# A change to a kernel

A Trainium2 kernel in raw Bass. Each change is traced through the code before it is run; then its result is given, and at the end why.

## The inputs

From the reference program:

~~~python
kernel_name = 'mk_conv_seq_d2_conv_nchw512_9f2b76'
~~~

The reference program's inputs, by name, type and shape:

~~~text
x: float32 [8, 512, 128, 128]
L0_conv_w_down: float32 [256, 2, 3, 3]
L0_conv_w_conv: float32 [8, 2]
L0_conv_w_up: float32 [512]
L1_conv_Wq: float32 [64, 512]
L1_conv_Wk: float32 [64, 512]
L1_conv_Wv: float32 [512, 512]
L1_conv_out_bias: float32 [1, 512, 1]
L1_conv_gamma: float32 [1]
~~~

## The kernel

This version passes the check below. Parts that the changes do not touch are left out, as marked.

~~~python
import concourse.bass as bass
from concourse import mybir
from contextlib import ExitStack
F32 = mybir.dt.float32
ALU = mybir.AluOpType
ACT = mybir.ActivationFunctionType
AX = mybir.AxisListType
B, C, H, W = 8, 512, 128, 128
P = 128
T, S = 2, 2
TS = T * S
HD, WD = H // 2, W // 2
POS = HD * WD
NT = POS // P
K, N = 8, 2
ITERS = 10
EPS = 1e-6
UV, LOW = 64, 8
HW = H * W
BN = B * N
# ... lines 21 to 25 left out
CONST_AT, CONST_N = {}, 0
# ... lines 27 to 30 left out
    def __init__(self, eng, sem, start=0):
        self.eng, self.sem, self.n = eng, sem, start
    def link(self, ins):
        self.n = self.n + 1
        ins.then_inc(self.sem, 1)
        self.eng.wait_ge(self.sem, self.n)
FREE = 1
def start_free(eng, sems):
    for sem in sems:
        eng.sem_inc(sem, FREE)
# ... lines 41 to 51 left out
    def sb(self, name, shape):
        return self.ctx.enter_context(self.nc.sbuf_tensor(f"{self.name}_{name}", shape, F32))
    def ps(self, name, shape):
        return self.ctx.enter_context(self.nc.psum_tensor(f"{self.name}_{name}", shape, F32))
    def sem(self, name):
        self.sems.append(self.nc.alloc_semaphore(f"{self.name}_{name}"))
        return self.sems[-1]
# ... lines 59 to 65 left out
SLOTS = 4
# ... lines 67 to 71 left out
def first_pass(nc, x, w_down, p_cols, consts, cst, p_sb, xd, xps):
    xv = x.rearrange("b (t g s) h w -> (b t) g s (h w)", t=T, s=S)
    with Scope(nc, "first") as sc:
        xt = [sc.sb(f"x{c}", [P, S, ROWS1 + 1, W]) for c in range(CH1)]
        wd = sc.sb("wd", [P, T, S * 9])
        acc = [sc.sb(f"acc{i}", [P, OUT1, WD]) for i in range(CH1)]
# ... lines 78 to 84 stand in the diff
        started = sc.sem("started")
        tapped = [sc.sem(f"tapped{c}") for c in range(2)]
# ... lines 87 to 91 left out
        multiplied = [sc.sem(f"multiplied{i}") for i in range(SLOTS)]
        freq_done, freq_read = sc.sem("freq_done"), sc.sem("freq_read")
        ident = cst[:, CONST_AT["ident"]]
        quads = CH1 * QUADS
        with nc.Block() as block:
            @block.sync
# ... lines 98 to 104 stand in the diff
                        sp.wait_ge(chunk_free[c], i + FREE)
                        above = 1 if c == 0 else 0
                        sp.dma_start(xt[c][:, :, above:, :].rearrange("g s h w -> g s (h w)"),
                                     xv[i, :, :, (c * ROWS1 - 1 + above) * W:(c + 1) * ROWS1 * W]
                                     ).then_inc(x_in[c], 16)
            @block.gpsimd
# ... lines 111 to 116 stand in the diff
                        pool.dma_start(xd.rearrange("b t g n -> (b t) g n")[i, :, c * OUT1 * WD:(c + 1) * OUT1 * WD],
                                       acc[c][:, :, :].rearrange("g h w -> g (h w)")).then_inc(xd_out[c], 16)
                        pool.wait_ge(xd_out[c], i * 16 + 16)
                        pool.sem_inc(stored[c], 1)
            @block.vector
            def _(dve):
                dve.wait_ge(top_zero, 1)
                start_free(dve, chunk_free)
                with dve.Fori(0, B) as b:
                    for t in range(T):
                        for c0 in range(0, CH1, 2):
                            i = b * T + t
                            base = (i * (CH1 // 2) + c0 // 2) * TAPS_LEFT
                            for n, (s, dh, dw) in enumerate(TAPS[1:]):
                                for c in (c0, c0 + 1):
                                    if n == 0:
                                        dve.wait_ge(x_in[c], i * 16 + 16)
# ... lines 134 to 138 left out
                                    nc.vector.scalar_tensor_tensor(
                                        out=acc[c][:, :, left:], in0=tap_window(xt[c], (s, dh, dw), OUT1),
                                        scalar=wd[:, t, k:k + 1], in1=acc[c][:, :, left:],
                                        op0=ALU.mult, op1=ALU.add).then_inc(tapped[c % 2], 1)
                            for c in (c0, c0 + 1):
                                dve.wait_ge(tapped[c % 2], base + TAPS_LEFT)
                                dve.sem_inc(chunk_free[c], 1)
# ... lines 146 to 152 stand in the diff
                with act.Fori(0, B) as b:
                    for t in range(T):
                        i = b * T + t
                        for q in range(quads):
                            slot, c = q % SLOTS, q // QUADS
                            if q % QUADS == 0:
                                act.wait_ge(x_in[c], i * 16 + 16)
                                act.wait_ge(stored[c], i + FREE)
                                nc.scalar.activation(acc[c][:, :, :], tap_window(xt[c], TAPS[0], OUT1), ACT.Copy,
                                                     scale=wd[:, t, first_tap:first_tap + 1]).then_inc(started, 1)
                            act.wait_ge(transposed, i * quads + q + 1)
                            act.wait_ge(multiplied[slot], i * (quads // SLOTS) + q // SLOTS + FREE)
                            nc.scalar.activation(xT[slot][:, :, :], tp[slot][:, :, :],
                                                 ACT.Copy).then_inc(copied[slot], 1)
                        act.wait_ge(freq_done, i + 1)
                        for s in range(S):
                            nc.scalar.activation(xps[:, i, s, :], freq_ps[s][:, 0:UV], ACT.Copy
# ... lines 170 to 176 stand in the diff
                    for t in range(T):
                        i = b * T + t
                        def transpose(q):
                            c, s, r = q // QUADS, q % QUADS // (QUADS // 2), q % (QUADS // 2) * 4
                            slot = q % SLOTS
                            if q % QUADS == 0:
                                pe.wait_ge(x_in[c], i * 16 + 16)
                            pe.wait_ge(copied[slot], i * (quads // SLOTS) + q // SLOTS + FREE)
                            for n in range(4):
                                last = nc.tensor.transpose(tp[slot][:, n, :], xt[c][:, s, 1 + r + n, :], ident)
                            last.then_inc(transposed, 1)
                        def multiply(q):
# ... lines 189 to 193 left out
                            for n in range(4):
                                row = c * ROWS1 + r + n
                                last = nc.tensor.matmul(freq_ps[s][:, 0:UV], xT[slot][:, n, :], p_sb[:, row, :],
                                                        start=row == 0, stop=row == H - 1)
                            last.then_inc(multiplied[slot], 1)
                        for q in range(quads + 2):
                            if q < quads:
                                transpose(q)
                                if q % QUADS == QUADS - 1:
                                    pe.wait_ge(transposed, i * quads + q + 1)
                                    pe.sem_inc(pe_read[q // QUADS], 1)
                            if q >= 2:
# ... lines 206 to 212 stand in the diff
        gram = sc.sb("gram", [P, T, T * P])
        square = sc.sb("square", [P, POS])
# ... lines 215 to 221 left out
        tp = [sc.ps(f"tp{i}", [P, 4, P]) for i in range(2)]
        gram_ps = [sc.ps(f"gram{t}", [P, 512]) for t in range(T)]
        dot_ps = sc.ps("dot", [P, 512])
# ... lines 225 to 230 stand in the diff
        dots, prods, c2s, labelled, counted, moved, chain_sem = (
            sc.sem(n) for n in ("dots", "prods", "c2s", "labelled", "counted", "moved", "chain"))
        replicated, rep_t, rep_copied = sc.sem("replicated"), sc.sem("rep_t"), sc.sem("rep_copied")
        ident, ones = cst[:, CONST_AT["ident"]], cst[:, CONST_AT["ones"]]
        groups = NT // 2
        with nc.Block() as block:
            @block.sync
# ... lines 238 to 243 stand in the diff
                for t in range(T):
                    dve.wait_ge(data_in[t], 16)
# ... lines 246 to 253 left out
                nc.vector.tensor_copy(wt[:, :, :].rearrange("p t k -> p (t k)"),
                                      cst[:, CONST_AT["pick0"]]).then_inc(moved, 1)
# ... lines 256 to 258 left out
                per = 13
                with dve.Fori(0, ITERS + 1) as i:
                    ch = Chain(dve, chain_sem, i * per + first)
# ... lines 262 to 290 left out
                    dve.sem_inc(moved, 1)
# ... lines 292 to 295 left out
            def _(act):
# ... lines 297 to 302 left out
                for n in range(groups):
                    act.wait_ge(transposed, n + 1)
                    nc.scalar.activation(xsT[:, 2 * n:2 * n + 2, :, :].rearrange("p a t g -> p (a t) g"),
                                         tp[n % 2][:, :, :], ACT.Copy).then_inc(copied, 1)
                for t in range(T):
                    act.wait_ge(gram_made, t + 1)
                    nc.scalar.activation(gram[:, t, :], gram_ps[t][:, 0:T * P], ACT.Copy).then_inc(gram_copied, 1)
                for t in range(T):
                    act.wait_ge(rep_t, t + 1)
                    nc.scalar.activation(oh_t[:, t, :], tp[t][:, 0, :], ACT.Copy).then_inc(rep_copied, 1)
                act.wait_ge(rep_copied, T)
            @block.tensor
            def _(pe):
# ... lines 316 to 347 left out
                for t in range(T):
                    pe.wait_ge(replicated, t + 1)
                    nc.tensor.transpose(tp[t][:, 0, :], rep[:, t, :, :].rearrange("p a k -> p (a k)"),
                                        ident).then_inc(rep_t, 1)
MEAN_CHUNKS = POS // 512
MEAN_LEAD = MEAN_CHUNKS + 1
def average_pass(nc, cst, q_cols, xd, ohn, ft, xpu):
    with Scope(nc, "average") as sc:
# ... lines 356 to 359 left out
        tp = [sc.ps(f"tp{i}", [P, 4, P]) for i in range(SLOTS)]
        mean_ps = [sc.ps(f"mean{a}", [P, 512]) for a in range(2)]
        freq_ps = [sc.ps(f"freq{a}", [P, T, UV]) for a in range(2)]
        const_in = sc.sem("const_in")
# ... lines 364 to 368 left out
        multiplied = [sc.sem(f"multiplied{i}") for i in range(SLOTS)]
        ident = cst[:, CONST_AT["ident"]]
        per = NT // 4
# ... lines 372 to 375 left out
        with nc.Block() as block:
            @block.sync
            def _(sp):
                sp.dma_start(q_sb[:, :, :], q_cols.rearrange("p (n k) -> p n k", k=UV)).then_inc(const_in, 16)
                with sp.Fori(0, B // 2) as h:
                    for a in range(2):
                        sp.wait_ge(mean_made, (h * 2 + a) * MEAN_CHUNKS + MEAN_LEAD - MEAN_CHUNKS)
                        for t in range(T):
                            sp.dma_start(dbuf[a][t][:, :], xd[h * 2 + a, t, :, :]).then_inc(d_in[a][t], 16)
            @block.tensor
            def _(pe):
                start_free(pe, multiplied)
                pe.sem_inc(mean_made, MEAN_LEAD)
                pe.wait_ge(const_in, 16)
                with pe.Fori(0, B // 2) as h:
                    for a in range(2):
                        b = h * 2 + a
                        d = dbuf[a]
                        def transpose(q):
                            t, n0, slot = q // per, q % per * 4, q % SLOTS
                            if q % per == 0:
                                pe.wait_ge(d_in[a][t], h * 16 + 16)
                            pe.wait_ge(copied[slot], b * turns + q // SLOTS + FREE)
                            for n in range(4):
                                last = nc.tensor.transpose(tp[slot][:, n, :], d[t][:, (n0 + n) * P:(n0 + n + 1) * P],
                                                           ident)
                            last.then_inc(transposed, 1)
                        def multiply(q):
# ... lines 404 to 410 left out
                            last.then_inc(multiplied[slot], 1)
# ... lines 412 to 428 left out
            def _(act):
                start_free(act, [*freq_read, *copied])
                with act.Fori(0, B // 2) as h:
                    for a in range(2):
                        b = h * 2 + a
                        for q in range(quads):
                            slot = q % SLOTS
                            act.wait_ge(transposed, b * quads + q + 1)
                            act.wait_ge(multiplied[slot], b * turns + q // SLOTS + FREE)
                            nc.scalar.activation(dT[slot][:, :, :], tp[slot][:, :, :], ACT.Copy
                                                 ).then_inc(copied[slot], 1)
                        act.wait_ge(multiplied[SLOTS - 1], b * turns + turns + FREE)
                        nc.scalar.activation(xpu[:, :, :].rearrange("p (b t) k -> p b t k", t=T)[:, b, :, :],
                                             freq_ps[a][:, :, :], ACT.Copy).then_inc(freq_read[a], 1)
            @block.vector
            def _(dve):
# ... lines 445 to 447 left out
                own = cst[:, CONST_AT["own_rows"]].rearrange("p (b c) -> p b c", b=B)
                with dve.Fori(0, B // 2) as h:
                    for a in range(2):
                        b = h * 2 + a
                        dve.wait_ge(mean_made, b * MEAN_CHUNKS + MEAN_LEAD - MEAN_CHUNKS)
                        nc.vector.tensor_tensor(placed[a][:, :, :, :],
                                                ohn[:, :, :].unsqueeze(2).broadcast_to([P, T, 2 * B, K]),
                                                own[:, b, :].unsqueeze(1).unsqueeze(3).broadcast_to([P, T, 2 * B, K]),
                                                ALU.mult).then_inc(placed_made, 1)
                        for r in range(MEAN_CHUNKS):
                            dve.wait_ge(mean_made, b * MEAN_CHUNKS + r + 1 + MEAN_LEAD)
# ... lines 459 to 464 stand in the diff
        wu = sc.sb("wu", [P, T, S])
        part = sc.sb("part", [P, UV])
# ... lines 467 to 471 left out
        ranked = sc.sb("ranked", [K, B * 2, K])
        wp = sc.sb("wp", [P, N])
# ... lines 474 to 479 stand in the diff
        c0, c1, box0, box1, ya, yb, ye, y = (sc.sb(n, [P, 1]) for n in ("c0", "c1", "box0", "box1", "ya", "yb",
                                                                      "ye", "y"))
        low = sc.sb("low", [P, B * T, UV])
        ymat, one_gate = sc.sb("ymat", [P, B]), sc.sb("one_gate", [P, T, B])
        tp = [sc.ps(f"tp{i}", [P, 4, P]) for i in range(2)]
        a_ps, b_ps, l_ps, m_ps, n_ps, c_ps = (sc.ps(n, [P, 512]) for n in ("a", "b", "l", "m", "n", "c"))
        const_in, chain_sem = sc.sem("const_in"), sc.sem("chain")
        squared, spread_sum, spread_made, order_made, picked = (
            sc.sem(n) for n in ("squared", "spread_sum", "spread_made", "order_made", "picked"))
        transposed, copied, means, params, weights, logs, logged, terms, scores, shifted, exped, resps, moments, \
# ... lines 490 to 495 stand in the diff
            return cst[:, CONST_AT[name]]
        groups = NT // 4
        with nc.Block() as block:
            @block.sync
            def _(sp):
                sp.dma_start(wc[:, :], w_conv).then_inc(const_in, 16)
                sp.dma_start(wu[:, :, :], w_up.rearrange("(t g s) -> g t s", t=T, s=S)).then_inc(const_in, 16)
            def parameters(pe, i):
                pe.wait_ge(ready, i + 1)
                nc.tensor.matmul(a_ps[:, 0:BN], k("sel_mu"), ms[:, :], start=True, stop=True)
                nc.tensor.matmul(b_ps[:, 0:BN], k("sel_ex"), ms[:, :], start=True, stop=True).then_inc(means, 1)
# ... lines 507 to 513 left out
            def _(pe):
                pe.wait_ge(const_in, 32)
                for n in range(groups):
# ... lines 517 to 519 left out
                    for j in range(4):
                        last = nc.tensor.transpose(tp[n % 2][:, j, :], ft[:, 4 * n + j, :], k("ident"))
                    last.then_inc(transposed, 1)
                pe.wait_ge(spread_sum, 1)
                nc.tensor.matmul(m_ps[:, 0:P], k("ones"), diag[:, :], start=True, stop=True).then_inc(spread_made, 1)
# ... lines 525 to 527 left out
                with pe.Fori(0, ITERS) as i:
                    parameters(pe, i)
# ... lines 530 to 543 stand in the diff
                pe.wait_ge(y_made, 1)
                for t in range(T):
                    last = nc.tensor.matmul(l_ps[:, t * B:(t + 1) * B], oh_t[:, t, :], ymat[:, :],
# ... lines 547 to 549 left out
            def _(act):
                for n in range(groups):
                    act.wait_ge(transposed, n + 1)
                    nc.scalar.activation(feat[:, 4 * n:4 * n + 4, :], tp[n % 2][:, :, :], ACT.Copy
                                         ).then_inc(copied, 1)
                with act.Fori(0, ITERS) as i:
# ... lines 556 to 561 stand in the diff
                nc.scalar.activation(ye[:, :], yb[:, :], ACT.Exp, scale=-1.0).then_inc(sig, 1)
            @block.vector
            def _(dve):
                ch = Chain(dve, chain_sem)
                dve.wait_ge(const_in, 32)
                def row_sum(out):
                    ch.link(nc.vector.tensor_reduce(
                        part[:, :], ft[:, :, :].rearrange("p n (a c) -> p (n a) c", a=2), AX.X, ALU.add))
                    ch.link(nc.vector.tensor_reduce(out, part[:, :], AX.X, ALU.add))
                row_sum(mean_c[:, :])
                ch.link(nc.vector.tensor_scalar(mean_c[:, :], mean_c[:, :], 1.0 / POS, None, ALU.mult))
                ch.link(nc.vector.tensor_scalar(ft[:, :, :], ft[:, :, :], mean_c[:, 0:1], None, ALU.subtract))
# ... lines 574 to 580 left out
                ch.link(nc.vector.tensor_scalar(diag[:, :], k("ident"), square_c[:, 0:1], None, ALU.mult))
                dve.sem_inc(spread_sum, 1)
# ... lines 583 to 593 left out
                ch.link(nc.vector.tensor_tensor(less[:, :, :], less[:, :, :], order[:, :, :], ALU.add))
                ch.link(nc.vector.tensor_reduce(rank[:, :], less[:, :, :], AX.X, ALU.add))
                ch.link(nc.vector.tensor_scalar(ranked[:, :, :],
                                                rank[0:K, :].unsqueeze(1).broadcast_to([K, B * 2, K]),
                                                cst[0:K, CONST_AT["rank"]], None, ALU.is_equal))
                dve.sem_inc(order_made, 1)
                dve.wait_ge(picked, 1)
                ch.link(nc.vector.tensor_copy(wp[:, :], c_ps[:, 0:N]))
                msv = ms[:, :].rearrange("p (b n) -> p b n", n=N)
                for n, (tile, pos) in enumerate(((0, 0), (NT - 1, P - 1))):
# ... lines 604 to 613 stand in the diff
                    dve.sem_inc(params, 1)
                    ch.link(nc.vector.reciprocal(iv[:, :], var[:, :]))
# ... lines 616 to 623 stand in the diff
                    ch.link(nc.vector.tensor_tensor(term[:, :], quad[:, :], k("mask_term"), ALU.mult))
                    dve.sem_inc(terms, 1)
                    dve.wait_ge(logs, i + 1)
                    dve.wait_ge(logged, i + 1)
                    ch.link(nc.vector.scalar_tensor_tensor(out=cs[:, :], in0=lnw[:, :], scalar=-0.5 * K * LOG2PI,
                                                           in1=c_ps[:, 0:BN], op0=ALU.add, op1=ALU.add))
                    dve.wait_ge(scores, i + 1)
                    ch.link(nc.vector.tensor_tensor(logit[:, :, :],
                                                    l_ps[:, :].rearrange("p (n c) -> p n c", c=BN),
                                                    cs[:, :].unsqueeze(1).broadcast_to([P, NT, BN]), ALU.add))
                    ch.link(nc.vector.tensor_tensor(top[:, :, :], lv[:, :, :, 0], lv[:, :, :, 1], ALU.max))
                    ch.link(nc.vector.tensor_tensor(lv, lv, top[:, :, :].unsqueeze(3).broadcast_to([P, NT, B, N]),
                                                    ALU.subtract))
                    dve.sem_inc(shifted, 1)
                    dve.wait_ge(exped, i + 1)
                    ch.link(nc.vector.tensor_tensor(tot[:, :, :], lv[:, :, :, 0], lv[:, :, :, 1], ALU.add))
                    ch.link(nc.vector.reciprocal(inv[:, :, :], tot[:, :, :]))
                    ch.link(nc.vector.tensor_tensor(
                        resp[:, :, :].rearrange("p n (b c) -> p n b c", c=N), lv,
                        inv[:, :, :].unsqueeze(3).broadcast_to([P, NT, B, N]), ALU.mult))
                    ch.link(nc.vector.tensor_reduce(rs[:, :], resp[:, :, :].rearrange("p n c -> p c n"),
                                                    AX.X, ALU.add))
                    dve.sem_inc(resps, 1)
                    dve.wait_ge(masses, i + 1)
                    ch.link(nc.vector.reciprocal(rn[:, :], n_ps[:, 0:BN]))
# ... lines 649 to 655 stand in the diff
                for src, dst in ((mu, mud), (var, vard)):
                    ch.link(nc.vector.tensor_tensor(w1[:, :], src[:, :], k("block"), ALU.mult))
                    ch.link(nc.vector.tensor_reduce(dst[:, :], w1[:, :].rearrange("p (b n) -> p n b", n=N),
                                                    AX.X, ALU.add))
                ch.link(nc.vector.tensor_scalar(muc[:, :], mud[:, :], mean_c[:, 0:1], None, ALU.add))
                ch.link(nc.vector.tensor_tensor(c0[:, :], vard[:, 0:1], vard[:, 1:2], ALU.is_le))
                ch.link(nc.vector.tensor_scalar(c1[:, :], c0[:, :], -1.0, 1.0, ALU.mult, ALU.add))
                for box, a, b in ((box0, c0, c1), (box1, c1, c0)):
                    ch.link(nc.vector.tensor_tensor(ya[:, :], muc[:, 0:1], a[:, :], ALU.mult))
                    ch.link(nc.vector.tensor_tensor(yb[:, :], muc[:, 1:2], b[:, :], ALU.mult))
                    ch.link(nc.vector.tensor_tensor(box[:, :], ya[:, :], yb[:, :], ALU.add))
# ... lines 667 to 669 left out
                dve.sem_inc(sig_in, 1)
# ... lines 671 to 674 left out
                dve.sem_inc(y_made, 1)
# ... lines 676 to 692 left out
UNITS = H // HALF
PAIRS = HALF // 2
FILLS = PAIRS + 1
BANKS = TS
# ... lines 697 to 700 left out
SET_UP = 5
CHUNK_LEAD = 2
# ... lines 703 to 716 stand in the diff
        part = sc.sb("part", [P, T, ROWS2, WD])
        scaled_rows = [sc.sb(f"scaled{i}", [P, T, S, ROWS2, WD]) for i in range(2)]
        zt = [sc.sb(f"zt{i}", [P, ROWS2, UV]) for i in range(2)]
        left = [sc.sb(f"left{i}", [P, HALF, TS, P]) for i in range(2)]
# ... lines 721 to 727 stand in the diff
        rk, den, rr = sc.sb("rk", [P, H]), sc.sb("den", [P, H]), sc.sb("rr", [P, H])
        pk = [sc.sb(f"pk{i}", [P, H // PIECES, UV]) for i in range(PKBUF)]
        a_sb, a_free, mx = sc.sb("a", [UV, UV]), sc.sb("a_free", [UV, UV]), sc.sb("mx", [UV, P])
        ms = sc.sb("ms", [UV, H])
        vt = sc.sb("vt", [P, C])
        gain, shift = sc.sb("gain", [P, TS]), sc.sb("shift", [P, TS])
# ... lines 734 to 740 stand in the diff
        set_up, weighted, interpolated, scaled = (sc.sem(n) for n in ("set_up", "weighted", "interpolated", "scaled"))
        zt_made, transposed, multiplied = sc.sem("zt_made"), sc.sem("transposed"), sc.sem("multiplied")
# ... lines 743 to 751 left out
        def k(name, rows=P):
            return cst[0:rows, CONST_AT[name]]
# ... lines 754 to 767 left out
        with nc.Block() as block:
            @block.sync
            def _(sp):
                def load_rows(b, m):
                    slot, n = m % 2, m % CH2
                    sp.wait_ge(weighted, b * CH2 + m + CHUNK_LEAD - 1)
                    batch = b + m // CH2
                    rows = xd[batch].rearrange("t g n -> g t n")
                    first, last = max(n * DROWS - 1, 0), min(n * DROWS + DROWS + 1, HD)
                    at = first - (n * DROWS - 1)
                    if n == 0:
                        sp.dma_start(dd[slot][:, :, 0, :], rows[:, :, 0:WD]).then_inc(dd_in[slot], 16)
                    if n == CH2 - 1:
                        sp.dma_start(dd[slot][:, :, HALO - 1, :], rows[:, :, (HD - 1) * WD:HD * WD]
# ... lines 782 to 792 stand in the diff
                        sp.wait_ge(y_out[i], (b * (UNITS // XBUF) + u // XBUF) * T * 16 + Y_LEAD)
                    for t in range(T):
                        sp.dma_start(xt[i][:, t, :, :, :].rearrange("g s h w -> g s (h w)"),
                                     xv[b + u // UNITS, t, :, :, u % UNITS * HALF * W:(u % UNITS + 1) * HALF * W]
                                     ).then_inc(x_in[i], 16)
                def store(b, u):
                    i = u % XBUF
                    sp.wait_ge(added[BANKS - 1], b * UNITS + u + 1 + FREE)
                    for t in range(T):
                        sp.dma_start(ov[b, t, :, :, u * HALF * W:(u + 1) * HALF * W],
                                     xt[i][:, t, :, :, :].rearrange("g s h w -> g s (h w)")).then_inc(y_out[i], 16)
                def prologue():
# ... lines 805 to 809 left out
                    for i in range(XBUF):
                        sp.sem_inc(y_out[i], Y_LEAD)
# ... lines 812 to 817 left out
                batches(sp, step, prologue)
                for i in range(XBUF):
# ... lines 820 to 826 stand in the diff
                def qkv(q, first):
                    if not first:
# ... lines 829 to 831 left out
                    for n in range(TS):
                        last = nc.tensor.matmul(st[0:UV, 512:1024], xp[:, n, :], wv_sb[:, n, :],
                                                start=n == 0, stop=n == TS - 1)
                    for j in range(2):
                        for n in range(TS):
                            last = nc.tensor.matmul(st[0:UV, j * UV:(j + 1) * UV], wqk_sb[:, n, j * UV:(j + 1) * UV],
                                                    xp[:, n, :], start=n == 0, stop=n == TS - 1)
# ... lines 839 to 846 left out
                def norm_rows(q, n):
# ... lines 848 to 850 left out
                    nc.tensor.matmul(st[:, 0:half], grams[:, j + 1:j + 3, :].rearrange("p a k -> p (a k)"),
                                     r_sb[:, a * half:(a + 1) * half], start=True, stop=True).then_inc(half_made, 1)
# ... lines 853 to 895 left out
                def fill(b, u, n):
# ... lines 897 to 902 left out
                    for i in range(TS if n < PAIRS else PAIRS):
                        if n < PAIRS:
                            r = a * HALF + 2 * n
                            src = scaled_rows[c][:, i // S, i % S, r:r + 2, :]
                        else:
                            r = a * HALF + 2 * i
                            src = zt[c][:, r:r + 2, :]
                        last = nc.tensor.transpose(tp[slot][:, i, :], src.rearrange("p h w -> p (h w)"), k("ident"))
                    last.then_inc(transposed, 1)
                def multiply(b, u, n):
# ... lines 913 to 920 left out
                    last.then_inc(multiplied, 1)
# ... lines 922 to 931 left out
                    if more:
                        stage(b + 1, u)
# ... lines 934 to 940 stand in the diff
                    if u == 2:
                        act.wait_ge(qk_made, q + 1)
                        nc.scalar.activation(qk[:, :, :].rearrange("p a k -> p (a k)"), st[0:UV, 0:2 * UV], ACT.Copy)
                        nc.scalar.activation(vx[0:UV, :], st[0:UV, 512:1024], ACT.Copy).then_inc(qk_copied, 1)
                    elif u == 4:
                        act.wait_ge(g_made, q + 1)
                        nc.scalar.activation(grams[:, 0:3, :].rearrange("p a k -> p (a k)"), st[0:UV, 0:3 * UV],
                                             ACT.Copy).then_inc(g_copied, 1)
# ... lines 949 to 951 left out
                    elif u == 25:
                        act.wait_ge(pk_used, q * PIECES + PIECES)
                        nc.scalar.activation(a_sb[:, :], st[0:UV, 0:UV], ACT.Copy).then_inc(a_copied, 1)
                    elif u == 30:
                        act.wait_ge(v_made, q + 1)
                        nc.scalar.activation(vt[:, :], st[:, 0:C], ACT.Copy, scale=gam[:, 0:1]).then_inc(vt_made, 1)
# ... lines 958 to 968 left out
                def copy(b, u, more):
                    m, a = chunk_of(u), u % 2
                    act.wait_ge(multiplied, (b * UNITS + u) * BANKS - BANKS + UNIT_LEAD)
# ... lines 972 to 1002 left out
            def _(dve):
# ... lines 1004 to 1010 stand in the diff
                                              inter[rows, 0:W].unsqueeze(1).broadcast_to([UV, PAIRS, W])
                                              ).then_inc(set_up, 1)
                dve.wait_ge(set_up, SET_UP)
                def take_rows(q, n):
                    rows = slice(n % 2 * H // 2, (n % 2 + 1) * H // 2)
                    dve.wait_ge(half_made, q * 4 + n + 1)
                    nc.vector.tensor_tensor(
                        m1[:, :, :], st[0:UV, 0:half].rearrange("p (h v) -> p h v", v=LOW),
                        k("dh_e", UV)[:, rows].unsqueeze(2).broadcast_to([UV, H // 2, LOW]), ALU.mult
                    ).then_inc(half_taken, 1)
                def take_columns(q, n, ch):
                    rows = slice(n % 2 * H // 2, (n % 2 + 1) * H // 2)
# ... lines 1023 to 1037 left out
                def stage(b, ahead, u, ch):
# ... lines 1039 to 1068 left out
                    elif u == 30:
# ... lines 1070 to 1076 left out
                        dve.sem_inc(factors_made, 1)
# ... lines 1078 to 1108 left out
                def add(b, u, n):
                    i = u % XBUF
                    if n == 0:
                        dve.wait_ge(x_in[i], (b * (UNITS // XBUF) + u // XBUF) * T * 16 + T * 16)
                    dve.wait_ge(multiplied, (b * UNITS + u) * BANKS + n + 1 + UNIT_LEAD)
                    nc.vector.tensor_tensor(xt[i][:, n // S, n % S, :, :], ob[n][:, :, :],
                                            xt[i][:, n // S, n % S, :, :], ALU.add).then_inc(added[n], 1)
# ... lines 1116 to 1128 left out
                def step(b, u, more):
# ... lines 1130 to 1136 left out
                    for n in range(BANKS):
                        add(b, u, n)
# ... lines 1139 to 1145 left out
def program(nc, x, w_down, w_conv, w_up, wqk, wv, bias, gamma, consts, p_cols, q_cols, r_cols, inter_cols, out):
    xd = nc.dram_tensor("downsampled", (B, T, P, POS), F32, kind="Internal").ap()
    with Scope(nc, "all") as sc:
        cst = sc.sb("const", [P, CONST_N])
        p_sb = sc.sb("p", [P, H, UV])
# ... lines 1151 to 1166 stand in the diff
    ind = 2.0 * np.arange(H) + 1.0
    d = np.stack([np.sqrt(2.0) / np.sqrt(H) * np.cos(u * ind * np.pi / (2.0 * H)) for u in range(LOW)]).astype(f)
    d[0, :] = 1.0 / np.sqrt(H)
    d = d.T
    p = (d[:, None, :, None] * d[None, :, None, :]).astype(f)
    p_cols = p.transpose(1, 0, 2, 3).reshape(W, H * UV)
    s = np.linspace(0.0, HD - 1.0, H).astype(f)
    i0 = np.floor(s).astype(int)
    i1 = np.minimum(i0 + 1, HD - 1)
    fr = (s - i0.astype(f)).astype(f)
    inter = np.zeros((H, HD), f)
    for h in range(H):
        inter[h, i0[h]] += f(1) - fr[h]
# ... lines 1180 to 1187 left out
    inter_cols = np.concatenate([np.concatenate([inter.T] * 2)] +
# ... lines 1189 to 1192 left out
    r_cols = r.reshape(UV, H * LOW)
# ... lines 1194 to 1199 left out
    wide = {
# ... lines 1201 to 1206 left out
        "before": np.tile((np.arange(K)[None, :] < np.arange(K)[:, None]).reshape(1, -1), (P, 1)),
# ... lines 1208 to 1216 left out
def kernel(x, L0_conv_w_down, L0_conv_w_conv, L0_conv_w_up, L1_conv_Wq, L1_conv_Wk, L1_conv_Wv, L1_conv_out_bias,
# ... lines 1218 to 1223 left out
    wv = by_group(L1_conv_Wv).reshape(P, TS, T, P, S).transpose(0, 1, 2, 4, 3).reshape(P, TS, C)
# ... lines 1225 to 1238 left out
~~~

## The check

Each version is built for the chip and then run in the instruction-level simulator with its race detector on. The run must end, and the outputs must be finite and agree with the reference within bounds. A version can fail by a data race, a semaphore race, a deadlock, NaN or inf, wrong values, a read of memory that it has not written, or a refusal by the build. The simulator fills memory that was never written with NaN and refuses most reads of bytes that still belong to an earlier tile.

## Change 1, to the kernel above

~~~diff
--- before.py
+++ after.py
@@ -78,7 +78,7 @@
         xT = [sc.sb(f"xT{i}", [P, 4, P]) for i in range(SLOTS)]
         tp = [sc.ps(f"tp{i}", [P, 4, P]) for i in range(SLOTS)]
         freq_ps = [sc.ps(f"freq{s}", [P, 512]) for s in range(S)]
-        const_in = sc.sem("const_in")
+        const_in, p_in = sc.sem("const_in"), sc.sem("p_in")
         x_in = [sc.sem(f"x_in{c}") for c in range(CH1)]
         pe_read = [sc.sem(f"pe_read{c}") for c in range(CH1)]
         top_zero = sc.sem("top_zero")
@@ -98,7 +98,6 @@
             def _(sp):
                 sp.dma_start(cst[:, :], consts).then_inc(const_in, 16)
                 sp.dma_start(wd[:, :, :], w_down.rearrange("(t g) s a b -> g t (s a b)", t=T)).then_inc(const_in, 16)
-                sp.dma_start(p_sb[:, :, :], p_cols.rearrange("w (h k) -> w h k", k=UV)).then_inc(const_in, 16)
                 with sp.Fori(0, B * T) as i:
                     for c in range(CH1):
                         sp.wait_ge(pe_read[c], i + FREE)
@@ -111,6 +110,8 @@
             def _(pool):
                 nc.gpsimd.memset(xt[0][:, :, 0, :], 0.0).then_inc(top_zero, 1)
                 start_free(pool, stored)
+                pool.wait_ge(x_in[0], 16)
+                pool.dma_start(p_sb[:, :, :], p_cols.rearrange("w (h k) -> w h k", k=UV)).then_inc(p_in, 16)
                 with pool.Fori(0, B * T) as i:
                     for c in range(CH1):
                         pool.wait_ge(tapped[c % 2], (i * (CH1 // 2) + c // 2 + 1) * TAPS_LEFT)
@@ -146,7 +147,7 @@
             @block.scalar
             def _(act):
                 start_free(act, [freq_read, *copied])
-                act.wait_ge(const_in, 48)
+                act.wait_ge(const_in, 32)
                 act.wait_ge(top_zero, 1)
                 s0, dh0, dw0 = TAPS[0]
                 first_tap = s0 * 9 + (dh0 + 1) * 3 + dw0 + 1
@@ -170,7 +171,8 @@
                                                  ).then_inc(freq_read, 1)
             @block.tensor
             def _(pe):
-                pe.wait_ge(const_in, 48)
+                pe.wait_ge(const_in, 32)
+                pe.wait_ge(p_in, 16)
                 pe.wait_ge(top_zero, 1)
                 start_free(pe, [*multiplied, *pe_read])
                 with pe.Fori(0, B) as b:
@@ -206,7 +208,7 @@
                                 multiply(q - 2)
                         pe.wait_ge(multiplied[(quads - 1) % SLOTS], (i + 1) * (quads // SLOTS) + FREE)
                         pe.sem_inc(freq_done, 1)
-def cluster_pass(nc, cst, xd, ohn, oh_t):
+def cluster_pass(nc, cst, xd, ohn, oh_t, later):
     with Scope(nc, "cluster") as sc:
         xx = sc.sb("xx", [P, T, POS])
         xsT = sc.sb("xsT", [P, NT, T, P])
@@ -225,6 +227,7 @@
         c2_ps = sc.ps("c2", [P, 512])
         cnt_ps = sc.ps("cnt", [P, 512])
         data_in = [sc.sem(f"data_in{t}") for t in range(T)]
+        later_in = sc.sem("later_in")
         normal, squared, transposed, copied = (
             sc.sem(n) for n in ("normal", "squared", "transposed", "copied"))
         gram_made, gram_copied = sc.sem("gram_made"), sc.sem("gram_copied")
@@ -238,6 +241,9 @@
             def _(sp):
                 for t in range(T):
                     sp.dma_start(xx[:, t, :], xd[0, t, :, :]).then_inc(data_in[t], 16)
+                for dst, src in later:
+                    sp.dma_start(dst, src).then_inc(later_in, 16)
+                sp.wait_ge(later_in, len(later) * 16)
             @block.vector
             def _(dve):
                 ch = Chain(dve, chain_sem)
@@ -459,6 +465,7 @@
                             cols = slice(r * 512, (r + 1) * 512)
                             nc.vector.tensor_tensor(flat[:, cols], flat[:, cols], mean_ps[r % 2][:, :], ALU.add
                                                     ).then_inc(mean_taken[r % 2], 1)
+CHUNKS_E = NT // 4
 def mixture_pass(nc, cst, w_conv, w_up, ft, feat, oh_t, xps, xpu, coef):
     with Scope(nc, "mix") as sc:
         wc = sc.sb("wc", [K, N])
@@ -474,6 +481,8 @@
         ms, mu, mu2, var, iv, quad, lnv, w1, w2, wmat, term, lnw, wb, cs, rs, rn = (
             sc.sb(n, [P, BN]) for n in ("ms", "mu", "mu2", "var", "iv", "quad", "lnv", "w1", "w2", "wmat", "term",
                                         "lnw", "wb", "cs", "rs", "rn"))
+        wide = sc.sb("wide", [P, CHUNKS_E * (P + BN)])
+        by_chunk = sc.sb("by_chunk", [P, 512])
         logit, resp = sc.sb("logit", [P, NT, BN]), sc.sb("resp", [P, NT, BN])
         top, tot, inv = (sc.sb(n, [P, NT, B]) for n in ("top", "tot", "inv"))
         mud, vard, muc = sc.sb("mud", [P, N]), sc.sb("vard", [P, N]), sc.sb("muc", [P, N])
@@ -490,6 +499,7 @@
             masses, ready = (sc.sem(n) for n in ("transposed", "copied", "means", "params", "weights", "logs",
                                                  "logged", "terms", "scores", "shifted", "exped", "resps",
                                                  "moments", "masses", "ready"))
+        by_chunk_made, by_chunk_copied = sc.sem("by_chunk_made"), sc.sem("by_chunk_copied")
         gated, sig, sig_in = sc.sem("gated"), sc.sem("sig"), sc.sem("sig_in")
         y_made, act_chain = sc.sem("y_made"), sc.sem("act_chain")
         def k(name):
@@ -530,14 +540,20 @@
                     pe.wait_ge(terms, i + 1)
                     nc.tensor.matmul(c_ps[:, 0:BN], k("ones"), term[:, :], start=True, stop=True).then_inc(logs, 1)
                     pe.wait_ge(weights, i + 1)
-                    for n in range(NT):
-                        last = nc.tensor.matmul(l_ps[:, n * BN:(n + 1) * BN], ft[:, n, :], wmat[:, :],
-                                                start=True, stop=True)
+                    for r in range(CHUNKS_E):
+                        last = nc.tensor.matmul(tp[0][:, :, :].rearrange("p j k -> p (j k)"), wide[:, r * P:(r + 1) * P],
+                                                ft[:, 4 * r:4 * r + 4, :].rearrange("p n k -> p (n k)"),
+                                                start=r == 0, stop=r == CHUNKS_E - 1)
+                    last.then_inc(by_chunk_made, 1)
+                    pe.wait_ge(by_chunk_copied, i + 1)
+                    for j in range(4):
+                        last = nc.tensor.transpose(l_ps[:, j * P:(j + 1) * P], by_chunk[:, j * P:(j + 1) * P],
+                                                   k("ident"))
                     last.then_inc(scores, 1)
                     pe.wait_ge(resps, i + 1)
                     nc.tensor.matmul(n_ps[:, 0:BN], k("ones"), rs[:, :], start=True, stop=True).then_inc(masses, 1)
                     for n in range(NT):
-                        last = nc.tensor.matmul(m_ps[:, 0:BN], feat[:, n, :], resp[:, n, :],
+                        last = nc.tensor.matmul(m_ps[:, 0:BN], feat[:, n, :], resp[:, n % 4 * CHUNKS_E + n // 4, :],
                                                 start=n == 0, stop=n == NT - 1)
                     last.then_inc(moments, 1)
                 parameters(pe, ITERS)
@@ -556,6 +572,9 @@
                     act.wait_ge(params, i + 1)
                     nc.scalar.activation(lnv[:, :], var[:, :], ACT.Ln).then_inc(act_chain, 1)
                     nc.scalar.activation(lnw[:, :], wb[:, :], ACT.Ln).then_inc(logged, 1)
+                    act.wait_ge(by_chunk_made, i + 1)
+                    nc.scalar.activation(by_chunk[:, :], tp[0][:, :, :].rearrange("p j k -> p (j k)"), ACT.Copy
+                                         ).then_inc(by_chunk_copied, 1)
                     act.wait_ge(shifted, i + 1)
                     nc.scalar.activation(logit[:, :, :], logit[:, :, :], ACT.Exp).then_inc(exped, 1)
                 act.wait_ge(sig_in, 1)
@@ -604,10 +623,11 @@
                     ch.link(nc.vector.tensor_tensor(msv[:, :, n], ft[:, tile, pos:pos + 1].broadcast_to([P, B]),
                                                     var_c[:, 0:1].broadcast_to([P, B]), ALU.add))
                 ch.link(nc.vector.memset(wb[:, :], 1.0 / N))
+                ch.link(nc.vector.memset(wide[:, :], 0.0))
                 dve.sem_inc(ready, 1)
                 first = ch.n
                 lv = logit[:, :, :].rearrange("p n (b c) -> p n b c", c=N)
-                per = 23
+                per = 22
                 with dve.Fori(0, ITERS) as i:
                     ch = Chain(dve, chain_sem, i * per + first)
                     dve_parameters(dve, ch, i)
@@ -616,8 +636,10 @@
                     ch.link(nc.vector.tensor_tensor(w1[:, :], mu[:, :], iv[:, :], ALU.mult))
                     ch.link(nc.vector.tensor_tensor(w2[:, :], iv[:, :], k("mask_x2"), ALU.mult))
                     ch.link(nc.vector.tensor_tensor(wmat[:, :], w1[:, :], k("mask_x"), ALU.mult))
-                    ch.link(nc.vector.tensor_tensor(wmat[:, :], wmat[:, :], w2[:, :], ALU.add))
-                    dve.sem_inc(weights, 1)
+                    nc.vector.tensor_tensor(
+                        wide[:, :].rearrange("p (r c) -> p r c", c=P + BN)[:, :, 0:BN],
+                        wmat[:, :].unsqueeze(1).broadcast_to([P, CHUNKS_E, BN]),
+                        w2[:, :].unsqueeze(1).broadcast_to([P, CHUNKS_E, BN]), ALU.add).then_inc(weights, 1)
                     ch.link(nc.vector.tensor_tensor(quad[:, :], mu2[:, :], iv[:, :], ALU.mult))
                     dve.wait_ge(act_chain, i + 1)
                     ch.link(nc.vector.tensor_tensor(quad[:, :], quad[:, :], lnv[:, :], ALU.add))
@@ -649,7 +671,6 @@
                     ch.link(nc.vector.tensor_scalar(wb[:, :], n_ps[:, 0:BN], 1.0 / POS, None, ALU.mult))
                     dve.wait_ge(moments, i + 1)
                     ch.link(nc.vector.tensor_tensor(ms[:, :], m_ps[:, 0:BN], rn[:, :], ALU.mult))
-                    assert isinstance(per, int)
                     dve.sem_inc(ready, 1)
                 ch = Chain(dve, chain_sem, ITERS * per + first)
                 dve_parameters(dve, ch, ITERS)
@@ -703,14 +724,10 @@
 FILL_LEAD = 2 * FILLS + 1
 UNIT_LEAD = BANKS + 1
 Y_LEAD = 16
-def second_pass(nc, x, cst, p_sb, r_cols, inter_cols, wqk, wv, bias, gamma, xd, xps, coef, out):
+def second_pass(nc, x, cst, p_sb, r_sb, inter, wqk_sb, wv_sb, vx, gam, xd, xps, coef, out):
     xv = x.rearrange("b (t g s) h w -> b t g s (h w)", t=T, s=S)
     ov = out.rearrange("b (t g s) h w -> b t g s (h w)", t=T, s=S)
     with Scope(nc, "second") as sc:
-        inter = sc.sb("inter", [P, W + 4 * HD])
-        r_sb = sc.sb("r", [UV, H * LOW])
-        wqk_sb, wv_sb = sc.sb("wqk", [P, TS, P]), sc.sb("wv", [P, TS, C])
-        gam = sc.sb("gam", [P, 1])
         xt = [sc.sb(f"x{i}", [P, T, S, HALF, W]) for i in range(XBUF)]
         dd = [sc.sb(f"dd{i}", [P, T, HALO, WD]) for i in range(2)]
         mid = [sc.sb(f"mid{i}", [P, T, ROWS2, WD]) for i in range(2)]
@@ -721,7 +738,6 @@
         right = [sc.sb(f"right{i}", [P, HALF, W]) for i in range(2)]
         xp = sc.sb("xp", [P, TS, UV])
         qk = sc.sb("qk", [UV, 2, UV])
-        vx = sc.sb("vx", [UV + 1, C])
         grams = sc.sb("grams", [UV, 4, UV])
         work, m1 = sc.sb("work", [P, H // 2, LOW]), sc.sb("m1", [UV, H // 2, LOW])
         lam2, lam = sc.sb("lam2", [P, 2, H]), sc.sb("lam", [P, 2, H])
@@ -734,7 +750,6 @@
         ob = [sc.ps(f"o{i}", [P, HALF, W]) for i in range(BANKS)]
         tp = [sc.ps(f"tp{i}", [P, 4, P]) for i in range(2)]
         st = sc.ps("st", [P, 1024])
-        const_in = sc.sem("const_in")
         x_in = [sc.sem(f"x_in{i}") for i in range(XBUF)]
         y_out = [sc.sem(f"y_out{i}") for i in range(XBUF)]
         dd_in = [sc.sem(f"dd_in{i}") for i in range(2)]
@@ -782,11 +797,6 @@
                                      ).then_inc(dd_in[slot], 16)
                     sp.dma_start(dd[slot][:, :, at:at + last - first, :].rearrange("g t h w -> g t (h w)"),
                                  rows[:, :, first * WD:last * WD]).then_inc(dd_in[slot], 16)
-                for dst, src in ((inter[:, :], inter_cols),
-                                 (r_sb[:, :], r_cols), (wqk_sb[:, :, :], wqk), (wv_sb[:, :, :], wv),
-                                 (vx[UV:UV + 1, :], bias),
-                                 (gam[:, :], gamma.rearrange("(a b) -> a b", b=1).broadcast_to([P, 1]))):
-                    sp.dma_start(dst, src).then_inc(const_in, 16)
                 def load_image(b, u, free=True):
                     i = u % XBUF
                     if free:
@@ -820,7 +830,6 @@
                     sp.wait_ge(y_out[i], B * UNITS // XBUF * T * 16 + Y_LEAD)
             @block.tensor
             def _(pe):
-                pe.wait_ge(const_in, 96)
                 pe.wait_ge(set_up, SET_UP)
                 pe.sem_inc(transposed, FILL_LEAD)
                 pe.sem_inc(multiplied, UNIT_LEAD)
@@ -934,7 +943,6 @@
                 batches(pe, step, prologue)
             @block.scalar
             def _(act):
-                act.wait_ge(const_in, 96)
                 start_free(act, copied)
                 act.sem_inc(scaled, CHUNK_LEAD)
                 def stage(q, u):
@@ -1004,7 +1012,6 @@
                 nc.vector.memset(grams[:, 3, :], 0.0).then_inc(set_up, 1)
                 start_free(dve, added)
                 dve.sem_inc(weighted, CHUNK_LEAD)
-                dve.wait_ge(const_in, 96)
                 for i in range(2):
                     for rows, e in ((hi, 0), (lo, 1)):
                         nc.vector.tensor_copy(right[i][rows, e:HALF:2, :],
@@ -1151,16 +1158,24 @@
         xps = sc.sb("xps", [P, B * T, S, UV])
         coef = sc.sb("coef", [P, B, T, S])
         first_pass(nc, x, w_down, p_cols, consts, cst, p_sb, xd, xps)
+        r_sb = sc.sb("r", [UV, H * LOW])
+        inter = sc.sb("inter", [P, W + 4 * HD])
+        wqk_sb, wv_sb = sc.sb("wqk", [P, TS, P]), sc.sb("wv", [P, TS, C])
+        vx = sc.sb("vx", [UV + 1, C])
+        gam = sc.sb("gam", [P, 1])
+        later = [(inter[:, :], inter_cols), (r_sb[:, :], r_cols), (wqk_sb[:, :, :], wqk), (wv_sb[:, :, :], wv),
+                 (vx[UV:UV + 1, :], bias),
+                 (gam[:, :], gamma.rearrange("(a b) -> a b", b=1).broadcast_to([P, 1]))]
         with Scope(nc, "gates") as sg:
             ohn = sg.sb("ohn", [P, T, K])
             oh_t = sg.sb("oh_t", [P, T, P])
-            cluster_pass(nc, cst, xd, ohn, oh_t)
+            cluster_pass(nc, cst, xd, ohn, oh_t, later)
             xpu = sg.sb("xpu", [P, B * T, UV])
             ft = sg.sb("ft", [P, NT, P])
             average_pass(nc, cst, q_cols, xd, ohn, ft, xpu)
             feat = sg.sb("feat", [P, NT, P])
             mixture_pass(nc, cst, w_conv, w_up, ft, feat, oh_t, xps, xpu, coef)
-        second_pass(nc, x, cst, p_sb, r_cols, inter_cols, wqk, wv, bias, gamma, xd, xps, coef, out)
+        second_pass(nc, x, cst, p_sb, r_sb, inter, wqk_sb, wv_sb, vx, gam, xd, xps, coef, out)
 def shape_constants():
     import numpy as np
     f = np.float32
~~~

### Trace

1. Inventory, in the diff's order.
- first_pass semaphores: `p_in` is added beside `const_in`.
- first_pass sync: the `p_sb` load is removed.
- first_pass gpsimd: `pool.wait_ge(x_in[0], 16)`, then the `p_sb` load incrementing `p_in`.
- first_pass scalar: the `const_in` wait drops from 48 to 32.
- first_pass tensor: `const_in` 32, then `pe.wait_ge(p_in, 16)`, both ahead of `start_free`.
- cluster_pass: parameter `later`, semaphore `later_in`, six DMAs on sync and a wait for their total.
- mixture_pass: `wide` [128, 1152], `by_chunk` [128, 512], two semaphores, new score matmuls through `tp[0]` and four transposes into `l_ps`, permuted `resp` index, one more ACT copy, `per` 22, a zero memset.
- second_pass: six tiles become parameters; `const_in` and its waits go.
- program: those six tiles are allocated after first_pass, and `later` is built.

2. The `const_in` counts in first_pass. Sync now issues two loads on it, 16 each, so the full count is 32. Both remaining waits ask for 32. The counts agree.

3. The new gpsimd order in first_pass. The stream is: memset with `top_zero`, `start_free(pool, stored)`, `pool.wait_ge(x_in[0], 16)`, the `p_sb` DMA with `.then_inc(p_in, 16)`, then the Fori. Question: who brings `x_in[0]` to 16, and does that producer need anything that comes after `p_in`?
- The only printed increment of `x_in[c]` is sync's x load, `.then_inc(x_in[c], 16)`.
- Before that load sync executes `sp.wait_ge(pe_read[c], i + FREE)`. For i = 0, c = 0 with FREE = 1, this needs `pe_read[0]` ≥ 1.
- Then comes `sp.wait_ge(chunk_free[c], i + FREE)`, which DVE supplies with `start_free(dve, chunk_free)` after `top_zero`. That one is met.

4. Who brings `pe_read[0]` to 1? There are two printed places, both on the tensor engine.
- `start_free(pe, [*multiplied, *pe_read])` adds FREE once.
- `pe.sem_inc(pe_read[q // QUADS], 1)` sits inside the PE loop, after transposes that themselves wait for `x_in[c]`.
- The other printed `start_free` calls of this pass cover `chunk_free`, `stored`, and `freq_read` with `copied`. None touches `pe_read`.

5. PE's stream as printed: `pe.wait_ge(const_in, 32)`, `pe.wait_ge(p_in, 16)`, `pe.wait_ge(top_zero, 1)`, then `start_free(pe, [*multiplied, *pe_read])`. The increment is a sequencer operation in PE's own stream, and an engine's stream does not pass a wait that is not met. The first increment of `pe_read[0]` therefore follows `p_in` = 16.

6. The machine run from all zeros:
- sync issues the two const loads, enters i = 0, c = 0, and stops at `pe_read[0]` ≥ 1 (value 0). No x load has been issued.
- gpsimd does the memset, frees `stored`, and stops at `x_in[0]` ≥ 16 (value 0). The `p_sb` load has not been issued.
- PE sees `const_in` = 32 and stops at `p_in` ≥ 16 (value 0). `pe_read` stays 0.
- ACT passes `const_in` and `top_zero`, then stops at `x_in[0]` for q = 0.
- DVE frees the chunks, then stops at `x_in[0]` ≥ 16.

The cycle is PE (`p_in`) → gpsimd (`x_in[0]`) → sync (`pe_read[0]`) → PE. No increment outside the cycle appears in the printed lines. In the earlier version PE waited only on `const_in`, which sync filled before its loop, so the cycle is new. It does not depend on timing, since every member reaches its wait on every schedule.

7. Could the DMA engines break the cycle? The Trainium skill's DMA page says DMA engines do not wait on semaphores; the issuing sequencer waits before dispatch. The x load is thus not in flight while sync is stopped, and no partial increment of `x_in[0]` can arrive.

8. Remaining places, briefly. Score layout: NT = 32, CHUNKS_E = 8, BN = 16, pitch 144. Block r starts at 144r, which is column 16r of window 128r. For r = 7 that is 1008 in 896..1023, and the preceding block ends at 879, below 896. Window r therefore holds one block at columns 16r..16r+15 and zeros elsewhere. Row 16r + c of `tp[0]` receives tile 4r + j, and after the transposes `l_ps` slot j·8 + r holds tile 4r + j, which matches `n % 4 * CHUNKS_E + n // 4`.

9. `tp[0]` between engines: PE's first write follows `terms`, which follows `act_chain`, set by an ACT instruction queued after all the feature copies; the skill's PSUM page calls the ACT queue strict FIFO. Later trips follow `by_chunk_copied`. `by_chunk` is rewritten only after the next `by_chunk_made`, which PE reaches after its transposes. The next write of `wide` follows `scores`.

10. Chain count: one link leaves the loop (the `wmat` add), 23 → 22. The `wide` memset link comes before `first = ch.n`, so it is included. The wide add reads `wmat` and `w2` after linked waits and raises `weights` itself on completion.

11. `later`: six DMAs give 96, and sync waits for `len(later) * 16` = 96 before its block ends. What orders that against the second pass lies in left-out Scope and Block lines. The moved tiles add 4096 + 1536 + 2048 + 8192 + 2048 + 4 = 17,924 bytes per partition while the gates run. Printed tiles of the cluster pass come to about 141 KiB with these, and the full total cannot be formed.

12. Weighing: the mixture change is consistent by its indices and waits, and `later` shows no fault in the printed lines. The ring of three waits in first_pass is certain and is met in the first pass, before any x load. The forecast is that the run never ends, or that the cycle is reported.

Verdict before the run: it deadlocks (chance of passing: 2 in 100).

### Result

The version deadlocked.

~~~text
DeadlockException: Deadlock detected!
simulate(): machine quiescent with 5 timeline(s) still parked — deadlock:
  Core 0: SP waits for PE, PE waits for PL, PL waits for SP.
  The program has branches, so an instruction said to be still to come may never run.
  Core 0: SP is stuck at I-62 (EventSemaphore, just before kernel.py:106): first_pe_read0 (Sem106) is 0 and must be >= 1. PE I-1444 (EventSemaphore) would add 1, but comes 4 instructions after I-1440, where PE is stuck; 2 more instructions would add to it.
  Core 0: PE is stuck at I-1440 (EventSemaphore): first_p_in (Sem101) is 0 and must be >= 16. PL I-99 (DMACopy, kernel.py:114) would add 16, but PL is stuck at it.
  Core 0: PL is stuck at I-99 (DMACopy, kernel.py:114): first_x_in0 (Sem102) is 0 and must be >= 16. SP I-67 (DMACopy, kernel.py:106) would add 16, but comes 2 instructions after I-62, where SP is stuck.
  Core 0: ACT is stuck at I-669 (RegisterAlu, just before kernel.py:162): first_x_in0 (Sem102) is 0 and must be >= 16. SP I-67 (DMACopy, kernel.py:106) would add 16, but comes 2 instructions after I-62, where SP is stuck.
  Core 0: DVE is stuck at I-11646 (FusedRegOps, just before kernel.py:140): first_x_in0 (Sem102) is 0 and must be >= 16. SP I-67 (DMACopy, kernel.py:106) would add 16, but comes 2 instructions after I-62, where SP is stuck.
~~~

## Trying a fix

Steps 5 and 6 found it: `first_pe_read0` stays 0 for SP because PE stands at `first_p_in`, four instructions earlier, while PL awaits `first_x_in0` = 16. The repair must free `pe_read` before PE waits for `p_in`, keeping the load behind the first x chunk.

~~~diff
--- before.py
+++ after.py
@@ -173,7 +173,7 @@
             def _(pe):
                 pe.wait_ge(const_in, 32)
-                pe.wait_ge(p_in, 16)
                 pe.wait_ge(top_zero, 1)
                 start_free(pe, [*multiplied, *pe_read])
+                pe.wait_ge(p_in, 16)
                 with pe.Fori(0, B) as b:
                     for t in range(T):
~~~

SP can now load chunk 0, which releases PL, whose load releases PE. PE still waits for `p_in` before its loop, so no matmul reads `p_sb` early, and no count changes. The second `x_in[0]` load still follows PE's reads of the first. The deadlock came in simulation, so the build had accepted the space total. The remaining risk is a fault hidden in the mixture changes or in the order between passes; it looks small. Chance of passing: 88 in 100.

The patched version passed the check.

The run confirms that freeing `pe_read` before the `p_in` wait ends the deadlock, and that no fault hid behind it in the simulator; the patched version was not run on a chip. The patch cures the fault, adds no order and keeps the load behind the first x chunk. Letting gpsimd wait for `const_in` in place of `x_in[0]` would also break the ring, but would give up that delay.

## Why change 1 failed

An increment placed after a wait in one engine's stream cannot help meet that wait. Here that help would have had to pass through SP and PL. Before the change, sync issued the `p_sb` load ahead of its loop, where nothing held it back. A chip would hang too: the Trainium skill's page on hangs lists unsatisfiable semaphore waits as a cause.

The trace in hindsight. The forecast was right. Steps 3 to 6 decided it, by following each wait back to its producer. One remark in step 6 is too narrow: before the change PE waited on `top_zero` as well as `const_in` ahead of `start_free`. Since gpsimd raises `top_zero` before any wait of its own, the cycle is still new. Recounted figures hold: 32 for `const_in`, block pitch 144, 96 for `later_in`, 17,924 bytes for the moved tiles. The patched version leaves the mixture and `later` changes as they were, so for the simulator its pass bears out steps 8 to 10 and settles the ordering and the space total left open in step 11, which says that it rests on left-out lines.

To carry over. When a load moves to another queue behind a new wait, follow that wait's producer back through every engine, and check that no increment it needs, an initial free credit included, comes only after a wait on the moved load.
